# A change to a kernel

A Trainium2 kernel in Tile. Each change is traced through the code before it is run; then its result is given, and at the end why.

## The inputs

From the reference program:

~~~python
kernel_name = 'mk_adj_ffn_d2_adj_256_47e885'
~~~

The reference program's inputs, by name, type and shape:

~~~text
x: float32 [4096, 256]
adj: float32 [4096, 4096]
L0_gnn_gcn_w: float32 [256, 256]
L0_gnn_gcn_b: float32 [256]
L0_gnn_ln_g: float32 [256]
L0_gnn_ln_b: float32 [256]
L0_gnn_w_in: float32 [256, 1024]
L0_gnn_conv_w: float32 [512, 4]
L0_gnn_conv_b: float32 [512]
L0_gnn_w_xp: float32 [512, 48]
L0_gnn_w_dt: float32 [16, 512]
L0_gnn_b_dt: float32 [512]
L0_gnn_A_log: float32 [512, 16]
L0_gnn_D_skip: float32 [512]
L0_gnn_w_out: float32 [512, 256]
L0_ffn_gate_w: float32 [256, 8]
L0_ffn_gate_b: float32 [8]
L0_ffn_W1: float32 [8, 256, 512]
L0_ffn_b1: float32 [8, 512]
L0_ffn_W2: float32 [8, 512, 256]
L0_ffn_b2: float32 [8, 256]
L1_gnn_W_proj: float32 [256, 256]
L1_gnn_b_proj: float32 [256]
L1_gnn_W_gcn: float32 [256, 256]
L1_gnn_b_gcn: float32 [256]
L1_ffn_router_w1: float32 [256, 128]
L1_ffn_router_b1: float32 [128]
L1_ffn_router_w2: float32 [128, 6]
L1_ffn_router_b2: float32 [6]
L1_ffn_expert_w1: float32 [6, 256, 256]
L1_ffn_expert_b1: float32 [6, 256]
L1_ffn_expert_w2: float32 [6, 256, 256]
L1_ffn_expert_b2: float32 [6, 256]
L1_ffn_expert_w3: float32 [6, 256, 256]
L1_ffn_expert_b3: float32 [6, 256]
~~~

## The kernel

This version passes the check below. Parts that the changes do not touch are left out, as marked.

~~~python
from contextlib import ExitStack
import concourse.bass as bass
import concourse.tile as tile
from concourse import mybir
from concourse.bass import ds
from concourse.masks import make_identity, make_upper_triangular
from concourse._compat import with_exitstack
F32 = mybir.dt.float32
BF16 = mybir.dt.bfloat16
I32 = mybir.dt.int32
AF = mybir.ActivationFunctionType
ALU = mybir.AluOpType
AX = mybir.AxisListType
PSUM = bass.MemoryType.PSUM
DRAM = bass.MemoryType.DRAM
P = 128
CW = 512
TPC = CW // P
TR = 256
# ... lines 20 to 25 left out
def kernel_body(ctx: ExitStack, tc: tile.TileContext, out: bass.AP, **a):
    nc = tc.nc
    x, adj, adjT = a["x"], a["adj"], a["adjT"]
    N, D = x.shape
    DB = D // P
    NT = N // P
    NC = N // CW
    DI = a["L0_gnn_w_out"].shape[0]
    MB = DI // P
    NS = a["L0_gnn_A_log"].shape[2]
    R = a["L0_gnn_w_dt"].shape[0]
    KC = a["L0_gnn_conv_w"].shape[2]
    E0 = a["L0_ffn_gate_w"].shape[2]
    HB = a["L0_ffn_b1"].shape[2]
    E1 = a["L1_ffn_router_w2"].shape[1]
    def tokens(ap, c):
        return ap[c * CW:(c + 1) * CW, :].rearrange("(t p) d -> p t d", p=P)
    const = ctx.enter_context(tc.tile_pool(name="const", bufs=1))
# ... lines 44 to 47 left out
    mhalf = const.tile([P, NT // 2], F32, name="mhalf")
    nc.gpsimd.memset(mhalf, -0.5)
    cmax = const.tile([1, NC], F32, name="cmax")
    x1d = [dram.tile([CW, D], F32, name=f"x1d{c}") for c in range(NC)]
    def load(pool, src, name, eng=None):
        t = pool.tile(list(src.shape), F32, name=name)
        (eng or nc.sync).dma_start(t, src)
        return t
    def load_bcast(pool, vec, name):
        t = pool.tile([P, vec.shape[1]], F32, name=name)
        nc.sync.dma_start(t, vec.to_broadcast([P, vec.shape[1]]))
        return t
    def layernorm(src, dst, scalar=False):
        T = src.shape[1]
        st = small.tile([P, T, 6], F32, name="ln_st")
        mv = small.tile([P, T, 2], F32, name="ln_mv")
        rs = small.tile([P, T], F32, name="ln_rs")
        for t in range(T):
# ... lines 66 to 68 left out
        nc.gpsimd.tensor_tensor(rs, rs, mhalf[:, :T], ALU.pow)
        if scalar:
            nm = small.tile([P, T], F32, name="ln_nm")
            nc.vector.scalar_tensor_tensor(nm, mv[:, :, 0], -1.0, rs, ALU.mult, ALU.mult)
        for t in range(T):
# ... lines 74 to 83 left out
    def transpose_chunk(psum, tag, src, evac):
        for k in range(DB):
            ps = psum.tile([P, CW], F32, name="ps_tr", tag=tag)
# ... lines 87 to 89 left out
    def router(ps, bias_b, E, rev, renorm, oh, wv, pool):
        T = ps.shape[1]
        lg = pool.tile([P, T, E], F32, name=f"rt_lg{T}")
        nc.vector.tensor_tensor(lg, ps, bias_b.unsqueeze(1).to_broadcast([P, T, E]), ALU.add)
        sh = [P, T, E]
        red = pool.tile([P, T, 6], F32, name=f"rt_red{T}")
        def col(i):
            return red[:, :, i:i + 1]
# ... lines 98 to 103 stand in the diff
        nc.vector.tensor_tensor(p, lg, col(1).to_broadcast(sh), ALU.mult)
        hots = [oh[:, :, 0, :], oh[:, :, 1, :]]
        q = p
        for i in range(2):
            best = col(2 + i)
            nc.vector.tensor_reduce(best, q, AX.X, ALU.max)
            nc.vector.tensor_tensor(hots[i], q, best.to_broadcast(sh), ALU.is_equal)
            nc.vector.tensor_tensor(hots[i], hots[i], rev, ALU.mult)
            nc.vector.tensor_reduce(col(4), hots[i], AX.X, ALU.max)
            nc.vector.tensor_tensor(hots[i], rev, col(4).to_broadcast(sh), ALU.is_equal)
# ... lines 114 to 119 stand in the diff
            nc.vector.tensor_tensor(col(3), col(3), col(2), ALU.subtract)
            nc.scalar.activation(col(4), col(3), AF.Exp)
            nc.vector.tensor_scalar(col(5), col(4), 1.0, None, ALU.add)
            nc.vector.reciprocal(wv[:, :, 0:1], col(5))
            nc.vector.tensor_tensor(wv[:, :, 1:2], col(4), wv[:, :, 0:1], ALU.mult)
    def layer_T(psum, tag, xT, w, func, bias, dst, kb, mb):
        for m in range(mb):
            ps = psum.tile([P, CW], F32, name="ps_lt", tag=tag)
            for k in range(kb):
                nc.tensor.matmul(
                    ps, w[:, k, m * P:(m + 1) * P], xT[:, k, :], start=(k == 0), stop=(k == kb - 1)
# ... lines 131 to 138 left out
    class Dispatch:
        def __init__(self, pool, E, name, batches, c0=0):
            self.E, self.pool, self.name, self.T, self.c0 = E, pool, name, batches, c0
            self.t0 = [sum(batches[:b]) for b in range(len(batches))]
            self.NT = NT = sum(batches)
            self.K = 2 * NT * P // TR + E - 1
            self.wv = pool.tile([P, NT, 2], F32, name=f"{name}_wv")
            self.hi = pool.tile([P, 2 * NT], F32, name=f"{name}_hi")
            self.lo = None
            self.row = {}
            self.xd = dram.tile([NT * P, D], F32, name=f"{name}_xd")
            self.S = 1 << (NT // TPC - 1).bit_length()
            self.ys = dram.tile([2 * self.S * CW + self.K * TR, D], F32, name=f"{name}_ys")
            self.count = pool.tile([P, 1, E], F32, name=f"{name}_count")
            self.start()
            self.sent = []
            self.oh = []
            for T in sorted(set(batches), reverse=True):
                n = batches.count(T)
                t = pool.tile([P, n, 2 * T + 1, E], BF16, name=f"{name}_oh{T}")
                nc.gpsimd.memset(t[:, :, :1, :], 0.0)
                self.oh += [t[:, b] for b in range(n)]
            self.rev = pool.tile([P, max(batches), E], F32, name=f"{name}_rev")
            nc.vector.tensor_scalar(
                self.rev, iota[:, :E].unsqueeze(1).to_broadcast([P, max(batches), E]),
                -1.0, float(E), ALU.mult, ALU.add,
            )
            self.group = pool.tile([P, NT, 2], BF16, name=f"{name}_group")
            for i in range(2):
                nc.vector.tensor_scalar(
                    self.group[:, :, i], iota[:, :NT], float(i * self.S * TPC), None, ALU.add
                )
        def start(self):
            nc.vector.tensor_scalar(
# ... lines 173 to 191 stand in the diff
                start=True, stop=True,
            )
# ... lines 194 to 199 stand in the diff
                flat, onesf[:, :1].to_broadcast([P, E * (G + 1)]), tot[:, :(G + 1) * E], 0.0,
                ALU.mult, ALU.add,
            )
            from_ = pool.tile([P, E, 1], F32, name="pl_from")
            nc.vector.tensor_tensor(
                from_, self.count.rearrange("p o e -> p e o"), at[:, :, :1], ALU.subtract
            )
            nc.vector.tensor_tensor(at, at, from_.to_broadcast([P, E, G + 1]), ALU.add)
            nc.vector.tensor_copy(self.count, at[:, :, G:].rearrange("p e o -> p o e"))
            one = at[:, :, :G]
# ... lines 210 to 215 stand in the diff
            nc.vector.tensor_tensor(
                one, one, oh[:, 1:, :].rearrange("p g e -> p e g"), ALU.mult
            )
            nc.vector.tensor_reduce(row, one.rearrange("p e g -> p g e"), AX.X, ALU.add)
            nc.vector.tensor_copy(rowi, row)
            nc.vector.tensor_scalar(loi, rowi, P - 1, None, ALU.bitwise_and)
            nc.vector.tensor_scalar(rowi, rowi, P.bit_length() - 1, None, ALU.arith_shift_right)
            nc.vector.tensor_copy(row, loi)
# ... lines 224 to 235 stand in the diff
            self.C = F * TR // P
            self.xd = dp.xd if xd is None else xd
            pool = dp.pool
            self.src = pool.tile([P, self.C], I32, name=f"{name}_src")
            self.dst = pool.tile([P, self.C], I32, name=f"{name}_dst")
# ... lines 241 to 251 stand in the diff
            base = small.tile([P, E], F32, name="tb_base", bufs=1)
            coef = small.tile([P, 1, E], F32, name="tb_coef", bufs=1)
            tmp = tp.tile([P, F, E], F32, name="tb_tmp", bufs=1)
            ge = tp.tile([P, F, E + 1], F32, name="tb_ge", bufs=1)
            ex = tp.tile([P, F], F32, name="tb_ex", bufs=1)
            slot = tp.tile([P, F, 2], F32, name="tb_slot", bufs=1)
# ... lines 258 to 265 left out
            if other is not None:
                nc.vector.tensor_tensor(nt, nt, other.used[:, :E], ALU.subtract)
# ... lines 268 to 283 left out
            if other is not None:
                nc.vector.scalar_tensor_tensor(
                    coef[:, 0, :], other.used[:, :E], 2.0, coef[:, 0, :], ALU.mult, ALU.add
# ... lines 287 to 291 left out
            )
            nc.vector.scalar_tensor_tensor(
                slot[:, :, 0], ge[:, :, E], -float(2 * SPAN), slot[:, :, 0], ALU.mult, ALU.add
# ... lines 295 to 301 stand in the diff
                eq = hots((P, 3, S, C))
                hot = eq[:, 2]
                nc.vector.tensor_tensor(
                    hot, slots, dp.hi[:, g0:g0 + S].unsqueeze(2).to_broadcast([P, S, C]),
                    ALU.is_equal,
                )
                nc.scalar.activation(eq[:, 0], hot, AF.Identity, scale=part1)
                nc.vector.tensor_tensor(
# ... lines 310 to 320 stand in the diff
            t4 = tp.tile([P, C], F32, name="tb_t4", bufs=1)
            no = tp.tile([P, C], F32, name="tb_no", bufs=1)
            tok = tp.tile([P, C], F32, name="tb_tok", bufs=1)
            nc.vector.tensor_copy(inv, ps[:, :2 * C].rearrange("p (a c) -> p a c", a=2))
            nc.vector.tensor_copy(grp, inv[:, 1, :])
            nc.vector.tensor_scalar(grp, grp, dp.S * TPC - 1, None, ALU.bitwise_and)
# ... lines 327 to 332 left out
            yield
            self.bias = []
            for n, b in enumerate(biases):
                bk = dp.pool.tile([P, b.shape[2], F], F32, name=f"{name}_b{n}")
                for m in range(b.shape[2]):
# ... lines 338 to 343 left out
                self.bias.append(bk)
# ... lines 345 to 352 left out
            nc.vector.tensor_scalar(inv[:, 1, :], iota[:, :C], float(P), part1, ALU.mult, ALU.add)
            nc.vector.tensor_scalar(
                inv[:, 1, :], inv[:, 1, :],
                float(2 * dp.S * CW + self.c0 * TR + TPC - 1), None, ALU.add,
# ... lines 357 to 366 left out
            yield
# ... lines 368 to 374 left out
        def put(self, k, yk):
            dp = self.dp
            for j in range(TR // P):
# ... lines 378 to 387 left out
                dp.sent.append(s_)
# ... lines 389 to 394 left out
    class Route:
        def __init__(self, dp, psum, tags, pool, fm, source, hidden, w, bias_b):
            self.dp, self.psum, self.tags, self.pool = dp, psum, tags, pool
            self.source, self.hidden, self.w, self.bias_b = source, hidden, w, bias_b
            self.ps = {}
            self.fm = fm
        def prepare(self, b):
            dp, E = self.dp, self.dp.E
            xn = self.pool.tile([P, TPC, D], F32, name="xn_r")
            c = dp.c0 + b
            layernorm(self.source[:, c * TPC:(c + 1) * TPC, :], xn)
            xT = self.pool.tile([P, DB, CW], F32, name="xnT_r", tag="fm", bufs=self.fm)
# ... lines 407 to 410 left out
            xT = self.hidden(xT)
# ... lines 412 to 417 left out
        def choose(self, b):
            dp, E = self.dp, self.dp.E
            logits = self.ps.pop(b)[:, :TPC * E].rearrange("p (t e) -> p t e", e=E)
            dp.choose(b, logits, self.bias_b, True, small)
            dp.place(b, self.psum, self.tags[2], small)
            dp.one_hot(b)
    def expert_tiles(jobs, psum, pool, weights, bias_out, layers, kb_out, also=None):
        ps_h, ps_o, ps_t = psum
        def finish(dp, k, w, bk, hT):
            ps = ps_o.tile([P, 2, D], F32, name="ps_y")
            for j in range(2):
                for m in range(kb_out):
                    nc.tensor.matmul(
                        ps[:, j, :], hT[:, m, j * P:(j + 1) * P], w[:, m, :],
# ... lines 432 to 436 left out
        def layer(w, xT, mb, func, bias, name):
            hT = pool.tile([P, mb, TR], F32, name=name)
            for mm in range(mb // 2):
                ps = ps_h.tile([P, 2, TR], F32, name="ps_h")
                for j in range(2):
                    m = 2 * mm + j
                    for d in range(DB):
                        nc.tensor.matmul(
                            ps[:, j, :], w[:, d, m * P:(m + 1) * P], xT[:, d, :],
                            start=(d == 0), stop=(d == DB - 1),
                        )
                    nc.scalar.activation(hT[:, m, :], ps[:, j, :], func, bias=bias[:, m])
            return hT
        def tile_of(dp, k, prev):
# ... lines 451 to 454 left out
            for n, (src, shape) in enumerate(weights):
                w = pool.tile(shape, F32, name=f"wk{n}", bufs=3)
                nc.sync.dma_start(w, src(e))
                ws.append(w)
            bk = pool.tile([P, D], F32, name="bk", bufs=3)
            nc.sync.dma_start(bk, bias_out[ds(e, 1), :].to_broadcast([P, D]))
            ps = ps_t.tile([P, DB, TR], F32, name="ps_xt")
            for d in range(DB):
# ... lines 463 to 466 left out
            hT = pool.tile([P, DB, TR], F32, name="xkT")
            nc.vector.tensor_copy(hT, ps)
            for n, (mb, func) in enumerate(layers):
                hT = layer(ws[n], hT, mb, func, dp.bias[n][:, :, k:k + 1], f"hk{n}")
                if n == 0 and prev is not None:
                    finish(*prev)
            return dp, k, ws[-1], bk, hT
# ... lines 474 to 479 left out
    def combine(dp, pool, c, src, dst, parts=1):
        T = TPC // parts
        yg = [pool.tile([P, TPC, D], F32, name="yg", bufs=3) for _ in range(2)]
        for t0 in range(0, TPC, T):
            for i in range(2):
                r0 = (i * dp.S + c) * CW
                rows = dp.ys[r0:r0 + CW, :].rearrange("(p t) d -> p t d", t=TPC)
                ld = nc.sync.dma_start(yg[i][:, t0:t0 + T, :], rows[:, t0:t0 + T, :])
                for o in dp.sent[-4:]:
                    after(ld, o)
        for t0 in range(0, TPC, T):
            for t in range(t0, t0 + T):
# ... lines 492 to 497 left out
            yield
    r0 = ctx.enter_context(tc.tile_pool(name="route0", bufs=1))
    big = ctx.enter_context(tc.tile_pool(name="big", bufs=1))
# ... lines 501 to 506 stand in the diff
        wp = s1.enter_context(tc.tile_pool(name="w_gnn0", bufs=1))
        w1p = s1.enter_context(tc.tile_pool(name="work1", bufs=1))
        w2p = s1.enter_context(tc.tile_pool(name="work2", bufs=2))
        adp = s1.enter_context(tc.tile_pool(name="adj0", bufs=3))
        ps_y = s1.enter_context(tc.tile_pool(name="ps_y", bufs=2, space=PSUM, reuse_waits="tile"))
        ps_pt = s1.enter_context(tc.tile_pool(name="ps_pt", bufs=1, space=PSUM, reuse_waits="tile"))
        ps_a = s1.enter_context(tc.tile_pool(name="ps_a", bufs=1, space=PSUM, reuse_waits="tile"))
        ps_m = s1.enter_context(tc.tile_pool(name="ps_m", bufs=1, space=PSUM, reuse_waits="tile"))
        def adjacency(r0, j4):
            at = adp.tile([P, 4, HW], F32, name="at")
            nc.sync.dma_start(
                at,
                adjT[j4 * 4 * P:(j4 + 1) * 4 * P, r0:r0 + HW].rearrange("(j p) i -> p j i", p=P),
            )
            return at
        HW = CW // 2
        ats = []
        for c in range(NC):
            sl = xl[:, c * TPC:(c + 1) * TPC, :]
            nc.sync.dma_start(sl, tokens(x, c))
            if 0 < c < 4:
                ats.append(adjacency(0, c - 1))
# ... lines 529 to 540 left out
        dp = Dispatch(r0, E0, "d0", [NT // 2, 2 * TPC, 2 * TPC])
        xd0 = dram.tile([N // 2, D], F32, name="d0_xdf")
        part0 = [
            Part(dp, "d0f", FIRST0, full=True, xd=xd0), Part(dp, "d0r", dp.K - FIRST0, FIRST0)
        ]
        sums, nmean, ssq, dev, shift0 = (
            r0.tile([P, NT], F32, name=f"x1_{n}") for n in ("sum", "mean", "ssq", "dev", "shift")
        )
        lgs = r0.tile([P, NT, E0], F32, name="lgs")
        junk = ra.tile([P, D], F32, name="junk")
        H = MB // 2
        GS = NS // 2
        STEPS = H * 2 * GS
# ... lines 554 to 562 left out
        def propagation(c):
            halves = psts[c] = []
            for r0 in range(c * CW, c * CW + CW, HW):
                pt = ps_pt.tile([P, DB, HW], F32, name="pt", tag="pt")
                for j4 in range(NT // 4):
                    at = ats.pop(0) if ats else adjacency(r0, j4)
                    for jj in range(4):
                        j = 4 * j4 + jj
                        for k in range(DB):
                            nc.tensor.matmul(
                                pt[:, k, :], xl[:, j, k * P:(k + 1) * P], at[:, jj, :],
                                start=(j == 0 and k == 0), stop=(j == NT - 1 and k == DB - 1),
                            )
                        yield
                pts = w1p.tile([P, DB, HW], F32, name="pts", bufs=2)
                nc.scalar.copy(pts, pt)
                halves.append(pts)
                yield True
        class Front:
# ... lines 582 to 597 left out
            def __init__(self, c):
                self.c = c
                self.pts = psts.pop(c)
                self.h = w1p.tile([P, TPC, D], F32, name="h", tag="h")
                self.st = small.tile([P, TPC, 6], F32, name="ln_st")
                self.mv = small.tile([P, TPC, 2], F32, name="ln_mv")
                self.rs = small.tile([P, TPC], F32, name="ln_rs")
                self.nm = small.tile([P, TPC], F32, name="ln_nm")
                self.ps, self.psy = {}, {}
            def at(self, i, plan=None):
# ... lines 608 to 610 left out
            def psum(self, key, shape=(P, CW)):
# ... lines 612 to 652 left out
            def do_turned(self, k):
                if k == 0:
                    self.hT = w1p.tile([P, DB, CW], F32, name="hT", tag="hT")
# ... lines 656 to 754 left out
        class Tail:
            def __init__(self, c, hh, kept=None, slow=False):
                self.c, self.hh, self.kept = c, hh, kept
                self.xr = None
                self.todo = [lambda: self.product(0), lambda: self.product(1), self.put]
                if slow:
                    self.todo.insert(2, lambda: None)
            rest = []
            @staticmethod
            def step(tails):
                while Tail.rest:
                    Tail.rest.pop()()
                if tails:
                    tails[0].todo.pop(0)()
                    if len(tails) > 1 and tails[1].xr is None:
                        tails[1].fetch()
                    if not tails[0].todo:
                        tails.pop(0)
# ... lines 773 to 779 left out
                    self.y = adp.tile([P, 4, HW], F32, name="at")
                    nc.sync.dma_start(self.y, self.kept[:, :, self.hh * HW:(self.hh + 1) * HW])
            def product(self, j):
                if self.xr is None:
                    self.fetch()
                if j == 0:
                    self.ps = ps_pt.tile([P, 2, D], F32, name="ps_out", tag="pt")
# ... lines 787 to 792 left out
            def put(self):
# ... lines 794 to 801 left out
                Tail.rest.append(self.squares)
# ... lines 803 to 812 left out
        class Norm:
            def __init__(self, c):
                self.c = c
# ... lines 816 to 828 left out
            def fetch(self):
                self.x = w1p.tile([P, TPC, D], F32, name="xn0", tag=("h", "hT")[self.c % 2])
                nc.sync.dma_start(self.x, tokens(x1d[self.c], 0))
            def normal(self):
# ... lines 833 to 839 left out
                if self.c < NC // 2:
                    nc.sync.dma_start(tokens(xd0, self.c), self.x)
            def turn(self):
                self.ps = []
                for k in range(DB):
                    ps = ps_m.tile([P, CW], F32, name="ps_xnT", tag=f"m{k}")
# ... lines 846 to 849 left out
                    self.ps.append(ps)
            def logits(self):
                xT = w1p.tile([P, DB, CW], F32, name="xnT0", tag="tmp")
                for k in range(DB):
                    nc.scalar.copy(xT[:, k, :], self.ps[k])
                ps = self.ps_l = ps_m.tile([P, TPC, E0], F32, name="ps_lg", tag="m1")
                for t in range(TPC):
                    for k in range(DB):
                        nc.tensor.matmul(
                            ps[:, t, :], xT[:, k, t * P:(t + 1) * P], gate_w[:, k, :],
                            start=(k == 0), stop=(k == DB - 1),
                        )
# ... lines 862 to 869 stand in the diff
            nm = Norm(c)
# ... lines 871 to 877 stand in the diff
                self.ps, self.xr = {}, []
            def fetch(self):
                for hh in range(2):
                    t = w1p.tile([P, 2, D], F32, name="xr", tag="pts", bufs=2)
                    nc.sync.dma_start(t, tokens(x, NC - 1)[:, 2 * hh:2 * hh + 2, :])
                    self.xr.append(t)
            def first(self, hh):
                self.ps[hh] = (ps_pt, ps_a)[hh].tile(
                    [P, 2, D], F32, name=f"ps_out{hh}", tag=("pt", "d2")[hh]
# ... lines 887 to 894 left out
            def add(self, hh, m):
                for j in range(2):
                    o = hh * HW + j * P
                    nc.tensor.matmul(
                        self.ps[hh][:, j, :], self.y[:, m, o:o + P], w_out[:, m, :],
                        start=(m == 0 and j == 0), stop=(m == MB - 1 and j == 1),
                    )
            def norm(self):
# ... lines 903 to 909 stand in the diff
                    for j in range(2):
                        nc.vector.bn_stats(st[:, t0 + j, :], self.ps[hh][:, j, :])
                        nc.vector.bn_aggr(mv[:, t0 + j, :], st[:, t0 + j, :])
# ... lines 913 to 918 left out
                    xn = adp.tile([P, 4, HW], F32, name="at")
                    for j in range(2):
                        nc.scalar.activation(
                            xn[:, j, :], self.ps[hh][:, j, :], AF.Identity,
                            bias=shift0[:, s0 + j:s0 + j + 1], scale=dev[:, s0 + j:s0 + j + 1],
                        )
                    nc.sync.dma_start(tokens(dp.xd, c)[:, t0:t0 + 2, :], xn[:, :2, :])
                    ps_t = (ps_m if hh == 0 else ps_a).tile(
                        [P, DB, HW], F32, name="ps_xnT7", tag=("m0", "d0")[hh]
                    )
                    for k in range(DB):
                        for j in range(2):
# ... lines 931 to 937 stand in the diff
                            nc.tensor.matmul(
                                ps_l[:, t0 + j, :], xT[:, k, j * P:(j + 1) * P], gate_w[:, k, :],
                                start=(k == 0), stop=(k == DB - 1),
                            )
                    done = nc.scalar.copy(lgs[:, s0:s0 + 2, :], ps_l[:, t0:t0 + 2, :])
                for hh in range(2):
# ... lines 944 to 949 stand in the diff
                self.half, r = divmod(i, 2 * GS)
                self.g, self.mi = divmod(r, 2)
                self.m = 2 * self.half + self.mi
                self.f = fronts[c]
                self.paired = c < NC - 1
            def inputs(self, prev):
                if self.mi == 0:
                    self.bb = w2p.tile([P, 2, CW], F32, name="bb")
                    self.cb = w2p.tile([P, 2, CW], F32, name="cb")
# ... lines 959 to 967 left out
            def decay(self, j):
                n = 2 * self.g + j
                last = self.c == NC - 1 and self.i > 20
                tag = banks.pop(0)
                if not last or tag != "d2":
                    banks.append(tag)
                else:
                    tag = banks.pop(0)
                    banks.append(tag)
# ... lines 977 to 998 left out
            def total(self):
                f, m = self.f, self.m
                if self.g == 0:
                    f.psy[m] = ps_y.tile([P, CW], F32, name="psy", tag="psy")
                    nc.tensor.matmul(
                        f.psy[m], dD[:, m, :], f.us[:, m, :], start=True, stop=False
                    )
                last = 0 if self.paired else 1
                for j in range(last + 1):
                    nc.tensor.matmul(
                        f.psy[m], ident, self.hc[:, j, :],
                        start=False, stop=(self.g == GS - 1 and j == last),
                    )
            def gate(self):
                f, m = self.f, self.m
                if self.g == GS - 1:
                    u = f.us[:, m, :]
                    nc.vector.tensor_tensor(u, f.psy.pop(m), f.zs[:, m, :], ALU.mult)
# ... lines 1017 to 1019 left out
        }):
            pe, dve = [PE_STEP] * STEPS, [DVE_STEP] * STEPS
            for i, names in [*Front.PLAN.items(), *Front.EARLY.items()]:
                for name in names:
                    pe[i % STEPS] += PE_COST.get(name.split()[0], 0.0)
                    dve[i % STEPS] += DVE_COST.get(name.split()[0], 0.0)
            pieces = [0] * STEPS
            for i, k in FILLED.items():
                pe[i] += k * PIECE
            for _ in range(2 * NT + 2 - sum(FILLED.values())):
                i = min(range(STEPS), key=lambda i: pe[i] - PE_RATIO * dve[i])
# ... lines 1031 to 1033 left out
            def advance(k=1, wait=False):
                while k > 0:
                    k -= 1
                    if next(prop, None) and wait:
# ... lines 1038 to 1040 left out
            advance(NT + 1)
# ... lines 1042 to 1058 left out
            gate_b = load_bcast(const, a["L0_ffn_gate_b"], "gate_b")
# ... lines 1060 to 1073 left out
            advance(NT + 1)
            fr.do_gcn(1)
            prop, left = propagation(1), 2 * NT + 2 - late
            for i in range(9, STEPS):
                fr.at(i, Front.EARLY)
                fr.at(i)
                k = min(FILL.get(i, 0), left)
# ... lines 1081 to 1086 stand in the diff
                if n == 0:
                    cur = Step(0, 0)
                    cur.inputs(None)
                    das = [cur.decay(0), cur.decay(1)]
                steps.append(cur)
                if i == 5 and c > 0:
                    if c < NC - 1:
                        kept[c - 1] = keep_gated(c - 1)
                    else:
                        tails.extend(Tail(c - 1, hh) for hh in range(2))
                if i == 8 and c == NC - 2:
                    tails.extend(
                        Tail(k, hh, kept[k], k < SLOW) for k in range(c) for hh in range(2)
                    )
                if i == 8:
                    fr = Front(c + 1) if c + 1 < NC else None
                    prop = propagation(c + 2) if c + 2 < NC else iter(())
                if i == STEPS - 1 and fr is not None:
                    fr.at(i, Front.EARLY)
                nxt = Step(*divmod(n + 1, STEPS)) if n + 1 < NC * STEPS else None
# ... lines 1107 to 1111 left out
                for j in range(2):
                    cur.scan(j, old[j])
                    if nxt is not None:
                        das.append(nxt.decay(j))
                if 7 < i < STEPS - 1 and fr is not None:
                    fr.at(i, Front.EARLY)
                if c == NC - 1 and i in NORMS:
# ... lines 1119 to 1123 left out
                while summed < n - 1 and (summed < n - 3 or not steps[summed].paired):
                    steps[summed].total()
                    gated.append(summed)
                    summed += 1
                if i < 8:
# ... lines 1129 to 1135 stand in the diff
                    if i == 22:
                        last = Last()
# ... lines 1138 to 1147 stand in the diff
                        owed = advance(owed, True)
                cur = nxt
            n = NC * STEPS
            while summed < n:
# ... lines 1152 to 1165 stand in the diff
    wp = ctx.enter_context(tc.tile_pool(name="w_ffn0", bufs=1, reuse_waits="tile"))
    early.close()
    with ExitStack() as s2:
        with ExitStack() as st:
            tp = st.enter_context(tc.tile_pool(name="tiles0", bufs=2, reuse_waits="tile"))
            psums = [
                st.enter_context(tc.tile_pool(name=n, bufs=f, space=PSUM, reuse_waits="tile"))
                for n, f in (("ps_h0", 3), ("ps_o0", 2), ("ps_t0", 2))
            ]
            ps_r = st.enter_context(tc.tile_pool(name="ps_r0", bufs=1, space=PSUM, reuse_waits="tile"))
            rp = st.enter_context(tc.tile_pool(name="routing0", bufs=2, reuse_waits="tile"))
# ... lines 1177 to 1184 stand in the diff
                    t0 = dp.t0[b]
                    dp.choose(b, lgs[:, t0:t0 + dp.T[b], :], gate_b, False, rp)
                    yield
                    dp.place(b, ps_r, "pl", rp)
                    yield
                    dp.one_hot(b)
                    yield
                yield from part0[1].tables(inverse(), rp, [b1], 2 * NT, part0[0])
            pieces, loads = others(), []
            def then0(n):
                if n < FIRST0 - 2:
                    for _ in range(3):
                        next(pieces, None)
                elif n == FIRST0 - 2:
                    assert next(pieces, None) is None
                    loads.append(load_bcast(keep, a["L1_gnn_b_gcn_row"], "b_gcn_b"))
                    loads.append(load(wp, a["L1_gnn_W_proj"], "w_proj"))
                    loads.append(load(wp, a["L1_gnn_b_proj"], "b_proj"))
                    loads.append(load(wp, a["L1_gnn_W_gcn"], "w_gcn"))
                elif n < FIRST0 - 1 + NC:
                    c = n - FIRST0 + 1
                    nc.sync.dma_start(x2[:, c * TPC:(c + 1) * TPC, :], tokens(x1d[c], 0))
            def tiles0(jobs, also=None):
                expert_tiles(
                    jobs, psums, tp,
                    [
                        (lambda e: a["L0_ffn_W1"][ds(e, 1)].rearrange("o (k p) h -> p (o k) h", p=P),
                         [P, DB, HB * P]),
# ... lines 1213 to 1218 left out
            tiles0(
                [(part0[0], k) for k in range(FIRST0)] + [(part0[1], k) for k in range(most0)],
# ... lines 1221 to 1224 left out
            nc.vector.tensor_copy(need, part0[1].tiles)
            need = nc.values_load(need[0:1, 0:1], min_val=0, max_val=dp.K)
            with tc.If(need > most0):
                tiles0([(part0[1], k) for k in range(most0, part0[1].F)])
        keep1 = ctx.enter_context(tc.tile_pool(name="keep1", bufs=1, reuse_waits="tile"))
        x3 = keep1.tile([P, NT, D], F32, name="x3")
# ... lines 1231 to 1236 left out
        lo1 = keep1.tile([P, 2 * NT, P], BF16, name="d1_lo")
        dp1 = [
            Dispatch(keep1, E1, "d1a", [TPC] * SPLIT),
            Dispatch(keep1, E1, "d1b", [TPC] * (NC - SPLIT), SPLIT),
        ]
        part1s = [Part(d, d.name + "p", d.K) for d in dp1]
        for d in dp1:
            g0 = 2 * TPC * d.c0
            d.lo = lo1[:, g0:g0 + 2 * d.NT, :]
        def route1(d, pool, psum, tags, fm):
            def hidden(xT):
                rh = pool.tile([P, 1, CW], F32, name="rh", bufs=1)
                layer_T(psum, tags[0], xT, rw1, AF.Relu, rb1, rh, DB, 1)
                return rh
            return Route(d, psum, tags, pool, fm, x3, hidden, rw2, rb2)
        wk = s2.enter_context(tc.tile_pool(name="work_g1", bufs=2, reuse_waits="tile"))
        tb = s2.enter_context(tc.tile_pool(name="tables1", bufs=2, reuse_waits="tile"))
        adp = s2.enter_context(tc.tile_pool(name="adj1", bufs=4, reuse_waits="tile"))
        ps_f = s2.enter_context(tc.tile_pool(name="ps_f", bufs=2, space=PSUM, reuse_waits="tile"))
        ps_m = s2.enter_context(tc.tile_pool(name="ps_m1", bufs=4, space=PSUM, reuse_waits="tile"))
        def node_features(c, parts):
            rows = x2[:, c * TPC:(c + 1) * TPC, :]
            xn = wk.tile([P, TPC, D], F32, name="xn", tag="xn_r")
            T = TPC // parts
            for i, _ in enumerate(combine(dp, wk, c, rows, rows, parts)):
                layernorm(rows[:, i * T:(i + 1) * T, :], xn[:, i * T:(i + 1) * T, :])
            xT = wk.tile([P, DB, CW], F32, name="xnT2", tag="fm", bufs=4)
# ... lines 1264 to 1277 left out
        def propagate1(c, before):
            pf = ps_f.tile([P, TPC, D], F32, name="pf")
            cnt = tb.tile([P, 2, CW], BF16, name="cnt", bufs=1)
            for j2 in range(NT // 2):
                before(j2)
                at = adp.tile([P, 2, CW], F32, name="at1")
# ... lines 1284 to 1323 left out
        def route_of(c):
            d = early[c >= SPLIT]
            table = None
            if c == NC - 2:
                table = part1s[0].tables(
                    ps_f.tile([P, TPC, D], F32, name="pf").rearrange("p t d -> p (t d)")[:, :CW],
                    tb, [eb1, eb2], 2 * dp1[0].NT, None,
                    lambda shape: wk.tile(list(shape), BF16, name="tb_eq", tag="yg", bufs=3),
                )
            def step(j2):
                if j2 == 2:
                    d.prepare(c - d.dp.c0)
                elif j2 == 6:
                    d.choose(c - d.dp.c0)
                elif table is not None:
                    next(table, None)
# ... lines 1340 to 1342 left out
    def tiles1(jobs, psum, pool, also=None):
# ... lines 1344 to 1353 left out
    def to_out(d, b, pool, parts=1):
        c, T = d.c0 + b, TPC // parts
        o = pool.tile([P, TPC, D], F32, name="oc")
        sent = []
        for i, _ in enumerate(combine(d, pool, b, x3[:, c * TPC:(c + 1) * TPC, :], o, parts)):
# ... lines 1359 to 1362 left out
    with ExitStack() as s4:
        tp = s4.enter_context(tc.tile_pool(name="tiles1", bufs=2, reuse_waits="tile"))
        psums = [
            s4.enter_context(tc.tile_pool(name=n, bufs=f, space=PSUM, reuse_waits="tile"))
# ... lines 1367 to 1370 left out
        rp = sr.enter_context(tc.tile_pool(name="route1", bufs=2, reuse_waits="tile"))
# ... lines 1372 to 1378 left out
                ps_r.tile([P, CW], F32, name="ps_inv", tag="m"), rp, [eb1, eb2], 2 * dp1[1].NT
# ... lines 1380 to 1382 left out
        def also(n):
            if n == few[0]:
                assert next(pieces, None) is None
                sr.close()
                op.append(s4.enter_context(tc.tile_pool(name="out1", bufs=2, reuse_waits="tile")))
# ... lines 1388 to 1404 left out
    with tc.If(again > 0):
        with ExitStack() as s3:
            gp = s3.enter_context(tc.tile_pool(name="topk", bufs=1))
            ps_t = s3.enter_context(tc.tile_pool(name="ps_t", bufs=2, space=PSUM))
            ps_m = s3.enter_context(tc.tile_pool(name="ps_m2", bufs=1, space=PSUM))
            with tc.For_i(0, NT, 1) as i:
# ... lines 1411 to 1417 left out
                eq = gp.tile([P, N], BF16, name="eq")
# ... lines 1419 to 1462 left out
        with ExitStack() as s3:
            kp = s3.enter_context(tc.tile_pool(name="again", bufs=1))
            d = Dispatch(kp, E1, "d2", [TPC] * NC)
            pt = Part(d, "d2p", d.K)
            d.lo = lo1
            with ExitStack() as sr:
                ps_r = sr.enter_context(tc.tile_pool(name="ps_r2", bufs=2, space=PSUM))
                rp = sr.enter_context(tc.tile_pool(name="route2", bufs=1))
# ... lines 1471 to 1474 left out
                ps = ps_r.tile([P, CW], F32, name="ps_inv", tag="m")
                for _ in pt.tables(ps, rp, [eb1, eb2], 2 * NT):
                    pass
            psums = [
                s3.enter_context(tc.tile_pool(name=n, bufs=f, space=PSUM))
                for n, f in (("ps_h2", 3), ("ps_o2", 2), ("ps_t2", 2))
            ]
            with tc.tile_pool(name="tiles2", bufs=2) as tp:
# ... lines 1483 to 1543 left out
~~~

## The check

Each version is built for the chip and then run in the instruction-level simulator with its race detector on. The run must end, and the outputs must be finite and agree with the reference within bounds. A version can fail by a data race, a semaphore race, a deadlock, NaN or inf, wrong values, a read of memory that it has not written, or a refusal by the build. The simulator fills memory that was never written with NaN and refuses most reads of bytes that still belong to an earlier tile. Tile gives a tile its slot at its first write; tiles of one tag take their slots in the order in which the code first writes them, while other ready work may be reordered; a deadlock over slots is found when the kernel is built.

## Change 1, to the kernel above

~~~diff
--- before.py
+++ after.py
@@ -98,6 +98,7 @@
         nc.vector.tensor_reduce(col(0), lg, AX.X, ALU.max)
         nc.vector.tensor_tensor(lg, lg, col(0).to_broadcast(sh), ALU.subtract)
         nc.scalar.activation(lg, lg, AF.Exp)
+        yield
         nc.vector.tensor_reduce(col(1), lg, AX.X, ALU.add)
         nc.vector.reciprocal(col(1), col(1))
         p = pool.tile(sh, F32, name=f"rt_p{T}")
@@ -114,6 +115,7 @@
             if i == 0:
                 nc.vector.scalar_tensor_tensor(lg, hots[0], -4.0, p, ALU.mult, ALU.add)
                 q = lg
+                yield
         if not renorm:
             nc.vector.tensor_copy(wv, red[:, :, 2:4])
         else:
@@ -173,19 +175,26 @@
                 self.count[:, 0, :], iota[:, :self.E], float(SPAN), None, ALU.mult
             )
         def choose(self, b, logits, bias_b, renorm, pool):
+            for _ in self.choosing(b, logits, bias_b, renorm, pool):
+                pass
+        def choosing(self, b, logits, bias_b, renorm, pool):
             T, t0 = self.T[b], self.t0[b]
             hots = self.oh[b][:, 1:, :].rearrange("p (t i) e -> p t i e", i=2)
-            router(
+            yield from router(
                 logits, bias_b, self.E, self.rev[:, :T, :], renorm, hots,
                 self.wv[:, t0:t0 + T, :], pool,
             )
         def place(self, b, psum, tag, pool):
+            for _ in self.placing(b, psum, tag, pool):
+                pass
+        def placing(self, b, psum, tag, pool, second=None):
             E, G, g0 = self.E, 2 * self.T[b], 2 * self.t0[b]
             oh = self.oh[b]
             ps = tot = psum.tile([P, CW], F32, name="ps_pl0", tag=tag)
             if (2 * G + 1) * E <= CW:
                 tot = ps[:, G * E:]
             else:
+                psum, tag = second or (psum, tag)
                 tot = psum.tile([P, CW], F32, name="ps_pl1", tag=tag)
             nc.tensor.matmul(
                 ps[:, :G * E], tri, oh[:, 1:, :].rearrange("p g e -> p e g"),
@@ -194,6 +203,7 @@
             nc.tensor.matmul(
                 tot[:, :(G + 1) * E], ones, oh.rearrange("p g e -> p e g"), start=True, stop=True
             )
+            yield
             flat = pool.tile([P, E * (G + 1)], F32, name=f"pl_at{G}")
             at = flat.rearrange("p (e g) -> p e g", e=E)
             nc.vector.tensor_tensor_scan(
@@ -210,6 +220,7 @@
             nc.vector.tensor_tensor(
                 one, one, ps[:, :G * E].rearrange("p (e g) -> p e g", e=E), ALU.add
             )
+            yield
             row = pool.tile([P, G], F32, name=f"pl_row{G}")
             rowi = pool.tile([P, G], I32, name=f"pl_rowi{G}")
             loi = pool.tile([P, G], I32, name=f"pl_loi{G}")
@@ -224,12 +235,38 @@
             nc.vector.tensor_copy(self.hi[:, g0:g0 + G], rowi)
             self.row[b] = row
         def one_hot(self, b):
+            for _ in self.one_hots(b):
+                pass
+        def one_hots(self, b):
             g0, G, S, row = 2 * self.t0[b], 2 * self.T[b], 2 * TPC, self.row.pop(b)
             for g in range(0, G, S):
                 nc.vector.tensor_tensor(
                     self.lo[:, g0 + g:g0 + g + S, :], iota.unsqueeze(1).to_broadcast([P, S, P]),
                     row[:, g:g + S].unsqueeze(2).to_broadcast([P, S, P]), ALU.is_equal,
                 )
+                yield
+    class Carve:
+        def __init__(self, room):
+            self.room, self.at, self.tags = room, 0, {}
+        def tile(self, shape, dtype, name, bufs=1):
+            if name not in self.tags:
+                size = shape[1] * (shape[2] if len(shape) > 2 else 1)
+                size *= shape[3] if len(shape) > 3 else 1
+                words = (size * (2 if dtype == BF16 else 4) + 31) // 32 * 8
+                self.tags[name] = [self.at, words, size, 0]
+                self.at += words * bufs
+                assert self.at <= self.room.shape[1]
+            at, words, size, n = tag = self.tags[name]
+            tag[3] = (n + 1) % bufs
+            t = self.room[:, at + words * n:at + words * (n + 1)]
+            if dtype != F32:
+                t = t.bitcast(dtype)
+            t = t[:, :size]
+            if len(shape) == 3:
+                t = t.rearrange("p (a b) -> p a b", b=shape[2])
+            elif len(shape) == 4:
+                t = t.rearrange("p (a b c) -> p a b c", b=shape[2], c=shape[3])
+            return t
     class Part:
         def __init__(self, dp, name, F, c0=0, full=False, xd=None):
             self.dp, self.name, self.F, self.c0, self.full = dp, name, F, c0, full
@@ -241,11 +278,12 @@
             self.exps = pool.tile([P, F], I32, name=f"{name}_exps")
             self.tiles = pool.tile([1, 1], F32, name=f"{name}_tiles")
             self.used = pool.tile([P, E0], F32, name=f"{name}_used") if full else None
-        def tables(self, ps, tp, biases, NG, other=None, hots=None):
+        def tables(self, ps, tp, biases, NG, other=None, hots=None, held=False):
             dp, E, F, C, name = self.dp, self.dp.E, self.F, self.C, self.name
             if hots is None:
                 def hots(shape):
-                    return tp.tile(list(shape), BF16, name="tb_eq", bufs=3)
+                    return tp.tile(list(shape), BF16, name="tb_eq", bufs=NG // S if held else 3)
+            S, eqs = 2 * TPC, {}
             nt = small.tile([P, E], F32, name="tb_nt", bufs=1)
             nti = small.tile([P, E], I32, name="tb_nti", bufs=1)
             ct = small.tile([P, 1, E], F32, name="tb_ct", bufs=1)
@@ -295,7 +333,12 @@
             )
             nc.vector.tensor_scalar(slot[:, :, 1], slot[:, :, 0], 1.0, None, ALU.add)
             yield
-            S = 2 * TPC
+            def products(ps, g0):
+                for g in range(S):
+                    nc.tensor.matmul(
+                        ps[:, :2 * C], dp.lo[:, g0 + g, :], eqs[g0][:, :2, g, :],
+                        start=(g0 + g == 0), stop=(g0 + g == NG - 1),
+                    )
             group = dp.group.rearrange("p t i -> p (t i)")
             slots = slot.rearrange("p f h -> p (f h)").unsqueeze(1).to_broadcast([P, S, C])
             for g0 in range(0, NG, S):
@@ -310,11 +353,14 @@
                     eq[:, 1], hot, group[:, g0:g0 + S].unsqueeze(2).to_broadcast([P, S, C]),
                     ALU.mult,
                 )
-                for g in range(S):
-                    nc.tensor.matmul(
-                        ps[:, :2 * C], dp.lo[:, g0 + g, :], eq[:, :2, g, :],
-                        start=(g0 + g == 0), stop=(g0 + g == NG - 1),
-                    )
+                eqs[g0] = eq
+                if not held:
+                    products(ps, g0)
+                yield
+            if held:
+                ps = ps()
+                for g0 in range(0, NG, S):
+                    products(ps, g0)
                 yield
             inv = tp.tile([P, 2, C], F32, name="tb_inv", bufs=1)
             grp = tp.tile([P, C], I32, name="tb_grp", bufs=1)
@@ -501,6 +547,7 @@
     gn = big.tile([P, NT, D], F32, name="gn")
     xl = gn
     onehots = gn[:, :NT // 2, :].bitcast(BF16).rearrange("p a (b c) -> p (a b) c", c=P)
+    room = Carve(gn[:, NT // 2:, :].rearrange("p a b -> p (a b)"))
     early = ExitStack()
     ra = early.enter_context(tc.tile_pool(name="route0a", bufs=1, side="right"))
     with ExitStack() as s1:
@@ -862,8 +909,10 @@
             def keep(self):
                 nc.scalar.copy(lgs[:, self.c * TPC:(self.c + 1) * TPC, :], self.ps_l)
         SLOW = 3
+        TAILS = {(NC - 2, i): 2 for i in range(24, STEPS)}
+        TAILS.update({(NC - 1, i): 0 for i in range(4)})
         NORMS, NPIECES = {}, {}
-        for i, c0, c1 in ((1, 0, 3), (13, 3, 5), (19, 5, 6), (25, 6, 7)):
+        for i, c0, c1 in ((1, 0, 4), (13, 4, 5), (19, 5, 6), (25, 6, 7)):
             NORMS[i] = lambda s0=c0 * TPC, n=(c1 - c0) * TPC: Norm.root(s0, n)
             NORMS[i + 1] = lambda s0=c0 * TPC, n=(c1 - c0) * TPC: Norm.shift(s0, n)
         for c in range(NC - 1):
@@ -871,7 +920,8 @@
             for d, piece in (
                 (-2, nm.fetch), (0, nm.normal), (1, nm.turn), (2, nm.logits), (3, nm.keep)
             ):
-                NPIECES.setdefault(10 + 3 * c + d, []).append(piece)
+                i = (10 + 2 * c if c < NC // 2 else 10 + 3 * c) + d
+                NPIECES.setdefault(i, []).append(piece)
         class Last:
             def __init__(self):
                 self.y = fronts[NC - 1].us
@@ -903,7 +953,7 @@
                 c = NC - 1
                 mv = small.tile([P, TPC, 2], F32, name="ln_mv")
                 st = small.tile([P, TPC, 6], F32, name="ln_st")
-                xn, xT = [], []
+                xTs = w1p.tile([P, 2, DB, HW], F32, name="xnT7", tag="h")
                 ps_l = ps_m.tile([P, TPC, E0], F32, name="ps_lg", tag="m1")
                 for hh in range(2):
                     t0, s0 = 2 * hh, c * TPC + 2 * hh
@@ -931,7 +981,7 @@
                             nc.tensor.transpose(
                                 ps_t[:, k, j * P:(j + 1) * P], xn[:, j, k * P:(k + 1) * P], ident
                             )
-                    xT = w1p.tile([P, DB, HW], F32, name="xnT7", tag=("h", "hT")[hh])
+                    xT = xTs[:, hh]
                     nc.scalar.copy(xT, ps_t)
                     for j in range(2):
                         for k in range(DB):
@@ -944,6 +994,21 @@
                     after(nc.scalar.copy(self.xr[hh], self.ps[hh]), done)
                     rows = tokens(x1d[c], 0)[:, 2 * hh:2 * hh + 2, :]
                     nc.sync.dma_start(rows, self.xr[hh])
+        def first_half(biases):
+            yield from dp.choosing(0, lgs[:, :dp.T[0], :], gate_b, False, ra)
+            yield
+            yield
+            yield from dp.placing(0, ps_pt, "pt", ra, (ps_m, "m0"))
+            table = part0[0].tables(
+                lambda: ps_m.tile([P, CW], F32, name="ps_inv", tag="m0"),
+                room, biases, NT, held=True,
+            )
+            next(table)
+            yield
+            for _ in dp.one_hots(0):
+                next(table)
+                yield
+            yield from table
         class Step:
             def __init__(self, c, i):
                 self.c, self.i = c, i
@@ -1081,6 +1146,9 @@
                 advance(k)
                 left -= k
             advance(left)
+            dp.lo = onehots
+            b1s = []
+            firsts = first_half(b1s)
             steps, tails, kept, gated, summed, owed = [], [], {}, [], 0, 0
             for n in range(NC * STEPS):
                 c, i = divmod(n, STEPS)
@@ -1129,7 +1197,8 @@
                     fronts[c].at(STEPS + i)
                 elif fr is not None:
                     fr.at(i)
-                Tail.step(tails)
+                for _ in range(TAILS.get((c, i), 1)):
+                    Tail.step(tails)
                 if c == NC - 1:
                     for piece in NPIECES.get(i, ()):
                         piece()
@@ -1138,10 +1207,12 @@
                         last.first(1)
                     elif i == 24:
                         last.fetch()
-                    elif i == 25:
+                    elif i == 26:
                         last.first(0)
                     elif i in (27, 28):
                         last.residual(i - 27)
+                    if i >= 20:
+                        next(firsts)
                 owed = advance(pieces[i] + owed, True)
                 if i == 7:
                     while owed:
@@ -1152,14 +1223,12 @@
                 steps[summed].total()
                 gated.append(summed)
                 summed += 1
+            next(firsts)
             for k in gated:
                 steps[k].gate()
             for m in range(H, MB):
                 for hh in range(2):
                     last.add(hh, m)
-        dp.lo = onehots
-        dp.choose(0, lgs[:, :dp.T[0], :], gate_b, False, ra)
-        dp.place(0, ps_y, "psy", ra)
         last.norm()
     keep = ctx.enter_context(tc.tile_pool(name="keep", bufs=1, reuse_waits="tile"))
     x2 = keep.tile([P, NT, D], F32, name="x2")
@@ -1177,8 +1246,8 @@
             def inverse():
                 return ps_r.tile([P, CW], F32, name="ps_inv", tag="pl")
             b1 = load(wp, a["L0_ffn_b1"], "b1")
-            dp.one_hot(0)
-            for _ in part0[0].tables(inverse(), rp, [b1], NT):
+            b1s.append(b1)
+            for _ in firsts:
                 pass
             def others():
                 for b in (1, 2):
~~~

### Trace

**Step 1. The hunks, in order.**
- `router`: two `yield`s, after the Exp and after the first pick.
- `choose` and `place` wrap the new generators `choosing` and `placing`. `second` picks another PSUM pool and tag for `ps_pl1`.
- Two `yield`s in `placing`, after the matmuls and after the read of `ps`.
- `one_hots` generator, and the class `Carve`, which cuts tiles out of one access pattern.
- `tables(held=...)`: `tb_eq` gets `NG // S` buffers, and the matmuls move into `products`, deferred when held.
- `room` is `gn[:, NT // 2:, :]`.
- `TAILS`, the new `NORMS` ranges, and earlier `NPIECES` for 0 < c < 4.
- `Last.norm`: one `xTs` tile on tag `h`.
- `first_half` uses tags `pt` and `m0`, pool `ra` and `room`.
- `dp.lo`, `b1s` and `firsts` are set before the loop. `last.first(0)` moves to i = 26.
- `next(firsts)` runs from i = 20 and once after the loop. The rest is drained after `b1s.append(b1)`.

**Step 2. Sizes.** `range(NC - 1)` with the last range `(25, 6, 7)` gives NC = 8 and NT = 32. The old schedule fixes STEPS. Chunks 0 to 2 have six slow tails of 4 steps, so 24 steps from (6, 8). With STEPS = 32 they end at (6, 31), `squares` runs at (7, 0) and `root` at (7, 1). That agrees with the old `(1, 0, 3)`.

**Step 3. Are chunks 0 to 3 summed before `root` at (7, 1)?**
- In c = 6, i = 8..23 gives steps 1 to 16, and i = 24..31 gives steps 17 to 32.
- Chunks 0 to 2 take 24 steps and chunk 3 takes 6, so its last `put` is step 30.
- Step 31 begins with `Tail.rest.pop()()`, its `squares`, at (6, 31), ahead of (7, 1).
- `root` now has n = 16 columns, and `mhalf` is `[P, NT // 2]`, 16 wide. The body of `root` is left out.

**Step 4. The later tails.** Steps 31 and 32 are both products of tail (4, 0), whose `put` comes at (7, 4).

| Tail | Last `put` | `squares` | `root` |
|---|---|---|---|
| (4, 1) | 7 | 8 | 13 |
| (5, 1) | 13 | 14 | 19 |
| (6, 1) | 19 | 20 | 25 |

Tag `pt` stays held over (7, 0..3). `propagation(7)` ends at (6, 7), and after that `prop` is `iter(())`, so no printed line asks for the slot meanwhile. At most `tails[0]` and `tails[1]` are fetched at once, against `bufs=3` for `at`.

**Step 5. Norm pieces two steps apart.** For c < 4, fetch is at 8 + 2c, turn at 11 + 2c, logits at 12 + 2c and keep at 13 + 2c.
- Tag `h`: chunk 0 is last read at 11, and chunk 2 is fetched at 12.
- Tag `hT`: chunk 1 turns at 13, and chunk 3 is fetched at 14.
- Can `turn(c + 1)` take `m1` while `ps_lg` of c is unread? Both fall on i = 13, 15 and 17. The lists are filled with c rising, so `keep(c)` is traced first and frees the slot.
- `keep(3)` is at 19, so `lgs[:, :16, :]` is written before the first read at i = 20.

**Step 6. Counting `next(firsts)`.** There are twelve calls for i = 20..31 and one after the loop.
- Calls 1 and 2 stop at the router's yields. Call 3 ends the router, and call 4 is empty.
- Call 5 (i = 24) issues the placing matmuls. Call 6 (i = 25) runs the scan and the add of `ps`.
- Call 7 (i = 26) writes `row` and `hi`, then runs the first section of `tables`.
- G = 32 and S = 8, so calls 8 to 11 (i = 27..30) each write 8 groups of `lo` and one `eq`, for g0 = 0, 8, 16 and 24.
- Call 12 (i = 31) runs `ps()` and 32 matmuls, with `start` at group 0 and `stop` at group 31.
- Call 13 copies `inv` and stops at the `yield` before `self.bias = []`.

The generator is not exhausted at call 13. `enumerate(biases)` is reached only in the drain, when the list holds `b1`. Parts of `tables` are left out, and the count uses the printed yields.

**Step 7. One-slot PSUM tags.**
- `pt`: the last tail leaves it at 19. `ps_pl0` is written at 24 and last read at 25 by `one, one, ps[:, :G * E]`. `last.first(0)` takes the slot at 26, after that read. At the old i = 25 it would have preceded call 6. Size: 512 fp32, one bank.
- `m0`, if `(2 * G + 1) * E` exceeds 512: `turn(4)` at 23 is copied out by `logits` at 24. That piece is traced before call 5 writes `ps_pl1`. The scan reads it at 25 and `turn(5)` follows at 26.
- `turn(6)` at 29 is copied at 30. `ps_inv` is written at 31 and read in call 13, before `ps_xnT7` in `last.norm()`.

Each holder's reader is traced before the next holder's first write, so no slot cycle forms. The Trainium skill, PSUM — Partial Sum Buffer, warns that a `first_mm` matmul clears the written-bits of its bank. `ps_inv` has its bank to itself for its whole group, and both placing matmuls are single start-and-stop groups.

**Step 8. `room` and `onehots` alias `xl`.** Is `xl` still needed when they are overwritten? The printed readers are the `propagation` matmuls, which end at (6, 7). The last Front pieces run at i < 8, and `Last.fetch` reloads `x` from DRAM. The first overwrite is at (7, 26). All of these are views of the one tile `gn`, so Tile orders each write after the earlier reads from its access history. `onehots` covers rows 0 to 15 and `room` rows 16 to 31, which are disjoint.

**Step 9. `Carve`.**
- `room` is 16 × D words. With DB = 2 from the tags `m0` and `m1`, that is 4096.
- One `eq` is 3·8·C bf16, or 12C words, so four take 48C.
- `n` is read before `tag[3]` advances, giving buffers 0, 1, 2 and 3. All four survive until `products`.
- FIRST0 is left out, so the total cannot be formed. K is 31 + E0, and even C = 64 needs 3072 words plus the small tables.
- Offsets are multiples of 8 words, so the bf16 and int32 bitcasts are aligned.
- The printed `tp.tile` calls pass only `name` and `bufs`, which `Carve.tile` accepts.
- `room` lies in pool `big`, outside `s1`, so the drain after `early.close()` touches live memory. Its lines 345 to 366 are partly left out.

**Step 10. `xTs` and callers.** `[P, 2, DB, HW]` is 1024 words, the size of tag `h`. Its last user, Norm 6, turns at 29. Each half is written by `nc.scalar.copy(xT, ps_t)` before its matmuls. The only printed call of `router` is now `yield from`, and `Route.choose` and `others` go through the draining wrappers. With `held` false, `products(ps, g0)` issues the old matmuls in the old place. No manual wait was removed.

**Step 11. Weighing.** Every moved read has its writer traced earlier, and every one-slot tag changes hands in a consistent order. The riskiest new access is `ps_inv` on `m0`, wedged between `turn(6)` and `last.norm()`. The added `next(firsts)` after the `while summed < n` loop closes it by reading the bank out first. The remaining risk lies in the left-out lines of `tables` and in the size of `room`. The forecast is that the version passes.

Verdict before the run: it passes the check (chance of passing: 82 in 100).

### Result

The version passed the check.

## Why change 1 passed

A near version deadlocked:

~~~text
DeadlockException: Deadlock detected!
Tile ps_pl1_7201 (needed by I-7203, InstMatmult from kernel.py::202) is waiting for a slot of tag 'pt' of pool 'ps_pt' (bufs=1); all of that tag's slots are held by ps_pl0_7200.
Tile da_7247 (needed by I-7248, InstActivation from kernel.py::1042) is waiting for a slot of tag 'd1' of pool 'ps_a' (bufs=1); all of that tag's slots are held by da_7207.
Tile cb_7329 (needed by I-7331, InstDMACopy from kernel.py::1024) is waiting for a slot of tag 'cb' (without tag= or offset=, a tile's tag is its name) of pool 'work2' (bufs=2); all of that tag's slots are held by cb_7172, cb_7241.
[cut]
~~~

From that version to this one:

~~~diff
--- before.py
+++ after.py
@@ -188,5 +188,5 @@
             for _ in self.placing(b, psum, tag, pool):
                 pass
-        def placing(self, b, psum, tag, pool):
+        def placing(self, b, psum, tag, pool, second=None):
             E, G, g0 = self.E, 2 * self.T[b], 2 * self.t0[b]
             oh = self.oh[b]
@@ -195,4 +195,5 @@
                 tot = ps[:, G * E:]
             else:
+                psum, tag = second or (psum, tag)
                 tot = psum.tile([P, CW], F32, name="ps_pl1", tag=tag)
             nc.tensor.matmul(
@@ -997,6 +998,6 @@
             yield from dp.choosing(0, lgs[:, :dp.T[0], :], gate_b, False, ra)
             yield
-            yield from dp.placing(0, ps_pt, "pt", ra)
             yield
+            yield from dp.placing(0, ps_pt, "pt", ra, (ps_m, "m0"))
             table = part0[0].tables(
                 lambda: ps_m.tile([P, CW], F32, name="ps_inv", tag="m0"),
@@ -1209,8 +1210,8 @@
                     elif i == 26:
                         last.first(0)
+                    elif i in (27, 28):
+                        last.residual(i - 27)
                     if i >= 20:
                         next(firsts)
-                    elif i in (27, 28):
-                        last.residual(i - 27)
                 owed = advance(pieces[i] + owed, True)
                 if i == 7:
~~~

The weakest place was the PSUM allocation in `placing`. For batch 0, G = 32, and the message names `ps_pl1`, so the `else` branch runs: 65·E exceeds 512 and `ps_pl0` and `ps_pl1` are live together. The last reader of `ps_pl0` is the add `one, one, ps[:, :G * E]`. It needs `one`, a view of the scan over `tot`, which is `ps_pl1`.

The rule comes from the message: `pt` in `ps_pt` has `bufs=1`, and a tile waits while its tag's slot is held. In the near version both tiles took `pt`. `ps_pl1_7201` waited for `ps_pl0_7200`, whose release needed `ps_pl1`. The waits of `da_7247` and `cb_7329` are likely downstream. The build found the cycle, so no program resulted.

`psum, tag = second or (psum, tag)` with `(ps_m, "m0")` gives `ps_pl1` its own slot. The moved `yield` puts that write at i = 24, after `logits` of chunk 4 has copied `m0` out; `turn(5)` takes the slot at 26, after the scan at 25. Whether the move was needed: not run. The last hunk is a separate repair: in the near version `elif i in (27, 28)` hung on `if i >= 20`, so `last.residual` was never called, a fault that the printed message does not report.

The original call used `ps_y`, `bufs=2`. The later batches on the one-slot tag `pl` have G = 16, so 33·E columns fit one tile, as they must for batch 0's `tot`.

On a chip. No chip run of this version is shown, and a pass in the simulator leaves that open.

The trace in hindsight. Step 7 decided it, with the call count of step 6: `ps_pl0` on `pt` and `ps_pl1` on `m0`, both written at 24 and read at 25. It left the `else` branch as an "if"; the near version's message shows it is taken. It never stated that both tiles on `pt` form a cycle, and step 11 ranked `ps_inv` riskier.

Steps 2 and 9 inferred STEPS and DB from constants. Steps 3, 6, 8 and 9 rested on left-out lines (`root`, `tables`, readers of `xl`, FIRST0). The pass settles, for the build and simulator only, that `room` suffices and the yield count works.

To carry over. When a call is moved to another PSUM pool or tag, count the tiles the callee holds live at once on the branch its real shapes take, and compare with that tag's `bufs`. Two tiles on a one-slot tag deadlock when the first one's last reader depends on the second.
